# A change to a kernel

A Trainium2 kernel in raw Bass. Each change is traced through the code before it is run; then its result is given, and at the end why.

## The inputs

From the reference program:

~~~python
kernel_name = 'mk_flamingo_gated_d4_seqx_r8_6b1b33'
~~~

The reference program's inputs, by name, type and shape:

~~~text
x: float32 [4, 256, 256]
ctx_2048: float32 [4, 512, 256]
mask_BxS2_ik0: int32 [4, 512]
mask_BxS2_bk0: bool [4, 512]
g_xattn: float32 [4]
g_ffn: float32 [4]
L0_xattn_Wq: float32 [256, 256]
L0_xattn_bq: float32 [256]
L0_xattn_Wk: float32 [256, 256]
L0_xattn_bk: float32 [256]
L0_xattn_Wv: float32 [256, 256]
L0_xattn_bv: float32 [256]
L0_xattn_Wo: float32 [256, 256]
L0_xattn_bo: float32 [256]
L0_xattn_ln_gamma: float32 [256]
L0_xattn_ln_beta: float32 [256]
L0_xattn_residual_scale: float32 []
L0_ffn_gate_w: float32 [8, 256]
L0_ffn_w_gate: float32 [8, 256, 176]
L0_ffn_w_up: float32 [8, 256, 176]
L0_ffn_w_down: float32 [8, 176, 256]
L0_ffn_shgate_w: float32 [256]
L0_ffn_shw_gate: float32 [256, 352]
L0_ffn_shw_up: float32 [256, 352]
L0_ffn_shw_down: float32 [352, 256]
L1_ffn_router_w: float32 [256, 8]
L1_ffn_shared_gate: float32 [256, 256]
L1_ffn_shared_up: float32 [256, 256]
L1_ffn_shared_down: float32 [256, 256]
L1_ffn_w_gate: float32 [8, 256, 128]
L1_ffn_w_up: float32 [8, 256, 128]
L1_ffn_w_down: float32 [8, 128, 256]
L2_xattn_wq: float32 [256, 256]
L2_xattn_bq: float32 [256]
L2_xattn_wkv: float32 [512, 256]
L2_xattn_bkv: float32 [512]
L2_xattn_wp: float32 [256, 256]
L2_xattn_bp: float32 [256]
L2_ffn_up_weight: float32 [1024, 256]
L2_ffn_down_weight: float32 [256, 1024]
L2_ffn_up_scale: float32 [1024]
L2_ffn_down_scale: float32 [256]
L2_ffn_output_scale: float32 [1]
L3_xattn_context_lens: int32 [1]
L3_xattn_Wq: float32 [256, 256]
L3_xattn_bq: float32 [256]
L3_xattn_gq: float32 [256]
L3_xattn_Wk: float32 [256, 256]
L3_xattn_bk: float32 [256]
L3_xattn_gk: float32 [256]
L3_xattn_Wv: float32 [256, 256]
L3_xattn_bv: float32 [256]
L3_xattn_Wk_img: float32 [256, 256]
L3_xattn_bk_img: float32 [256]
L3_xattn_gk_img: float32 [256]
L3_xattn_Wv_img: float32 [256, 256]
L3_xattn_bv_img: float32 [256]
L3_xattn_Wo: float32 [256, 256]
L3_xattn_bo: float32 [256]
L3_ffn_gate_w: float32 [16, 256]
L3_ffn_w1: float32 [16, 352, 256]
L3_ffn_w2: float32 [16, 256, 176]
L3_ffn_shared_w1: float32 [704, 256]
L3_ffn_shared_w2: float32 [256, 352]
~~~

## The kernel

This version passes the check below. Parts that the changes do not touch are left out, as marked.

~~~python
from contextlib import ExitStack
import numpy as np
import concourse.bass as bass
from concourse import mybir
F32 = mybir.dt.float32
F32R = mybir.dt.float32r
I32 = mybir.dt.int32
U8 = mybir.dt.uint8
ACT = mybir.ActivationFunctionType
ALU = mybir.AluOpType
AX = mybir.AxisListType
P = 128
# ... lines 13 to 36 left out
UNITS = [f["E"] * f["H"] + f["HS"] if f else 1024 for f in FFN]
TILES = [-(-u // P) for u in UNITS]
# ... lines 39 to 44 left out
RAWS = 4
# ... lines 46 to 92 left out
SENDS = {2: [("kw", 14), ("qw", 18)], 3: [("kw", 15), ("qw", 15)]}
# ... lines 94 to 254 left out
class Plan:
    def __init__(self, blk):
# ... lines 257 to 275 left out
        self.bank, self.before, self.left = {}, {}, {}
        turn = {}
        early = [st for n, some in led.items() if n < TILES[blk - 1] + 2 for st in some]
# ... lines 279 to 305 left out
        last = {}
# ... lines 307 to 312 left out
def flamingo(nc, a, out):
# ... lines 314 to 344 left out
    ff_raw = at("ff_raw", PREG, [P, RAWS, BW])
    ff_wh = at("ff_wh", PREG + RAWS * BW * 4, [P, 2, BW], F32R)
    ff_wl = at("ff_wl", PREG + (RAWS + 2) * BW * 4, [P, 2, 3 * D], F32R)
# ... lines 348 to 434 left out
    wm = {f: [nc.dram_tensor(f"weights_out{f}{h}", (TILES[f], RUNS, HALF), F32, kind="Internal").ap() for h in range(2)]
# ... lines 436 to 478 left out
    def passes(eng, dst, lhs, rhs, start=True, stop=True, groups=KC):
# ... lines 480 to 550 left out
        def add_bias(eng, dst, mat, m=P, stop=True):
# ... lines 552 to 769 left out
        def act(eng, between={}):
# ... lines 771 to 900 left out
        def pool_root(eng, n, src, dst, width, times=None):
# ... lines 902 to 907 left out
        def pool(eng, between={}):
# ... lines 909 to 986 left out
        def dve(eng, between={}):
# ... lines 988 to 1260 left out
        def sp(eng, first_weights, between={}):
# ... lines 1262 to 1289 left out
    def counts(f, kind):
        n = 2 * TILES[f]
# ... lines 1292 to 1299 left out
        if kind in ("f_d0", "f_d1", "f_d2", "f_d3"):
            return len(range(int(kind[3]), n, RAWS))
        if f == 2:
            return 0
        if kind in ("d_fw0", "d_fw1"):
            return TILES[f]
# ... lines 1306 to 1317 left out
    class Part:
        def __init__(self, f):
            self.f, self.sign = f, f == 2
            self.E, self.K = (0, 0) if self.sign else (FFN[f]["E"], FFN[f]["K"])
# ... lines 1322 to 1352 left out
        def turned_hi(self, eng, h, c, bank):
            self.w(eng, "f_xt", KC * h + c + 1)
            then(eng.activation(self.tensors["xh"][h][:, c, :], psum[:, bank, :], ACT.Copy), "f_hi")
            if h == 0 and c == 1 and not self.sign:
                eng.wait_ge(sems["d_gate"], 16 * (ROUTED.index(self.f) + 1))
                then(eng.activation(gate_hi[:, :, :], gate_raw[:, :, :], ACT.Copy), "f_gh")
        def turned_lo(self, eng, h, c, bank):
# ... lines 1360 to 1362 left out
            if h == 0 and c == 1 and not self.sign:
# ... lines 1364 to 1433 left out
    def feed_forward(f):
        part = ff_parts[f]
        blocks = a[f"ff{f}"]
        sign = f == 2
        tiles = TILES[f]
        N = 2 * tiles
        ff = part.tensors
        ff_s, ff_w, ff_hh, ff_hl = ff["s"], ff["w"], ff["hh"], ff["hl"]
        def raw(n):
            return ff["first"][n] if n < 2 else ff_raw[:, n % RAWS, :]
        def product(slot):
            return psum[:, (GATE_BANKS if sign else UP_BANKS)[slot], :]
        w = part.w
        at = {n: list(names) for n, names in HOOKS[f].items()}
        for n, some in LEADS.get(f + 1, {}).items():
            assert n <= N - 2 and (n >= tiles + 2 or all(st[0] != "ln" for st in some))
# ... lines 1450 to 1455 left out
        def half_of(some):
            return some // tiles
# ... lines 1458 to 1463 left out
        def program(eng, body, does):
            hooks = hooked(eng, does)
            for n in range(2, N):
                body(n)
                if n < N - 1:
                    hooks.get(n, lambda: None)()
        def pe(eng, heads=None, lead=None):
            def gate(n, slot, h):
                w(eng, "f_w1h" if sign else "f_w1r", n + 1)
                w(eng, "f_hr" if sign else "f_sw", n - 1)
                lhs = [wcols(ff_wh, BG, slot)] + ([] if sign else [wcols(ff_wl, BG, slot)])
# ... lines 1475 to 1481 left out
            def down(n, slot, h, first=False):
                w(eng, "f_w2h" if sign else "f_w2r", n + 1)
                w(eng, "f_hr", n + 1)
                c0 = SD if sign else BD
                rhs = [lambda c: ff_wh[:, slot, c0:c0 + D]]
                if not sign:
# ... lines 1488 to 1509 left out
            if not sign:
# ... lines 1511 to 1515 left out
            if not sign:
# ... lines 1517 to 1520 left out
            def body(n):
                h, slot = half_of(n), n % 2
                if n == tiles:
                    w(eng, "f_lo", 2 * KC)
                gate(n, slot, h)
                if n == tiles + 2 and f + 1 in LEADS:
# ... lines 1527 to 1530 left out
                down(n - 2, slot, half_of(n - 2), first=n in (2, tiles + 2))
                if not sign:
                    up(n, slot, h)
            program(eng, body, does)
            for n in (N - 2, N - 1):
                down(n, n % 2, 1)
        def landings(n):
            return 16 * (ff_before(f, f"f_d{n % RAWS}") + n // RAWS + 1)
        def loaded(eng, n):
            eng.wait_ge(sems[f"d_fu{n % RAWS}"], landings(n))
        def loaded_down(eng, n):
            eng.wait_ge(sems[f"d_fd{n % RAWS}"], landings(n))
        def act(eng, heads=None, lead=None):
            def half_hi(n, slot):
                if n == 0:
                    w(eng, "f_w2h" if sign else "f_w2r", 2)
# ... lines 1547 to 1549 left out
            def split_up(n, slot):
                loaded(eng, n)
                if sign:
# ... lines 1553 to 1560 left out
            def split_down(n, slot):
                loaded_down(eng, n)
                w(eng, "f_dd", n - 1)
                c0 = SD if sign else BD
                then(eng.activation(ff_wh[:, slot, c0:c0 + D], raw(n)[:, c0:c0 + D],
                                    ACT.Sign if sign else ACT.Copy), "f_w2h")
# ... lines 1567 to 1580 left out
            if not sign:
# ... lines 1582 to 1587 left out
            def body(n):
                slot = n % 2
                if n < N - 1:
                    split_up(n + 1, 1 - slot)
                half_hi(n - 1, 1 - slot)
                if not sign:
# ... lines 1594 to 1596 left out
            half_hi(N - 1, (N - 1) % 2)
        def pool(eng, heads=None, lead=None, extra=None):
# ... lines 1599 to 1609 left out
            if sign:
# ... lines 1611 to 1621 left out
            def body(n):
                if n < N - 1:
# ... lines 1624 to 1626 left out
        def dve(eng, heads=None, lead=None):
# ... lines 1628 to 1646 left out
            def add(e, h):
                w(e, "f_dd", tiles * (h + 1))
                if sign:
                    e.wait_ge(sems["d_down"], 16)
                for t in range(4 * h, 4 * h + 4):
                    xt_ = x[:, t, :]
                    if sign:
# ... lines 1654 to 1657 left out
                    then(ins, "f_acc")
            does = {"clear": lambda e: part.clear(e),
                    "statistics": lambda e, h: part.statistics(e, h), "normal": lambda e, h: part.normalize(e, h),
                    "halves": lambda e, h: [part.turned_lo(e, h, c, B1 + c) for c in range(KC)],
                    "route": lambda e, h, p: part.route(e, h, p, B1),
                    "add": add,
                    "late": lambda e, *name: heads.late(*name), "lead": lambda e, n: lead.lead(n), "mem": lambda e, name: lead(name)}
            hooks = hooked(eng, does)
            hooks.get(-1, lambda: None)()
            hooks.get(0, lambda: None)()
            if sign:
                relu(0, 0)
                relu(1, 1)
                half_lo(0, 0)
            else:
                weighted(0, 0)
                gated(0, 0)
                weighted(1, 1)
                half_lo(0, 0)
                gated(1, 1)
            hooks.get(1, lambda: None)()
            def body(n):
                slot = n % 2
                half_lo(n - 1, 1 - slot)
                if sign:
                    relu(n, slot)
                else:
                    weighted(n, slot)
                    gated(n, slot)
            program(eng, body, does)
            half_lo(N - 1, (N - 1) % 2)
            add(eng, 1)
            w(eng, "f_acc", T)
        pieces = ((0, SD), (SD, SW)) if sign else ((0, BD), (BD, BW))
        def load_tile(eng, n):
            slot = n % RAWS
            for name, free, (c0, c1) in zip("ud", ("f_w1h", "f_w2h") if sign else ("f_w1r", "f_w2r"), pieces):
                if n >= 2 + RAWS:
                    w(eng, free, n - RAWS + 1)
                elif n > 1:
                    if f != 1:
                        attention_over(eng, f, "o_full")
                    if n >= RAWS:
                        eng.wait_ge(sems[f"d_f{name}{slot}"], landings(n - RAWS))
                eng.dma_start(raw(n)[:, c0:c1], blocks[bass.ds(n % tiles, 1), :, c0:c1].rearrange(
                    "one p c -> p (one c)")).then_inc(sems[f"d_f{name}{slot}"], 16)
        def sp_first(eng, first, last):
            for n in range(first, last):
                load_tile(eng, n)
        def weights_out(eng, h):
            spec, ends = FFN[f], RUNS * tiles
            runs = wm[f][h].rearrange("t g c -> (t g) c")
            e0, each = spec["HS"] // RUN if SHARED_FIRST[f] else 0, spec["H"] // RUN
            e1 = e0 + spec["E"] * each
            w(eng, "f_cth", h + 1)
            src = combine[h][0:spec["E"], :].rearrange("e (one c) -> e one c", one=1)
            eng.dma_start(runs[e0:e1, :].rearrange("(e g) c -> e g c", g=each),
                          src.to_broadcast([spec["E"], each, HALF])).then_inc(sems["d_wm"], 16)
            s0, s1 = (0, e0) if e0 else (e1, ends)
            src = combine[h][spec["E"]:spec["E"] + 1, :].rearrange("e (one c) -> e one c", one=1)
            eng.dma_start(runs[s0:s1, :].rearrange("(one g) c -> one g c", one=1),
                          src.to_broadcast([1, s1 - s0, HALF])).then_inc(sems["d_wm"], 16)
        ones = 2 if SHARED_FIRST.get(f) else 0
        def load_weights(eng, n):
            slot, h = n % 2, half_of(n)
            w(eng, "f_sw", n - 1)
            if n % tiles < ones:
                eng.dma_start(ff_w[:, slot, :], a["one"].to_broadcast([P, HALF])).then_inc(sems[f"d_fw{slot}"], 16)
                return
            if n % tiles == ones:
                eng.wait_ge(sems["d_wm"], weights_written(f, h))
            src = wm[f][h][bass.ds(n % tiles, 1), :, :].rearrange("one g (r c) -> (one g) r c", r=1)
            eng.dma_start(ff_w[:, slot, :], src.to_broadcast([RUNS, RUN, HALF])).then_inc(sems[f"d_fw{slot}"], 16)
        def sp_weights(eng):
            if f != 1:
                eng.wait_ge(sems["st_full"], before_attention("st_full", f) + UNITS_OF_BATCH * (B - 1))
            for n in range(ones):
                load_weights(eng, n)
            weights_out(eng, 0)
            for n in range(ones, 2):
# ... lines 1738 to 1751 stand in the diff
            wait(eng, "c_xn", b + 1)
            wait(eng, "c_lo", b)
            for c in range(KC):
                for qt in range(QT):
                    last = eng.transpose(psum[:, turned_bank(b), c * S + qt * P:c * S + (qt + 1) * P],
                                         xn[:, qt, c * P:(c + 1) * P], ident)
            then(last, "c_xt")
        def scores(i):
            b, qt = divmod(i, QT)
            wait(eng, "c_lo", b + 1)
            wait(eng, "c_pn", i - 1)
            dst = psum[:, 4 + i % 2, :]
            passes(eng, dst, [lambda c: xt_hi[:, c, qt * P:(qt + 1) * P],
                              lambda c: xt_lo[:, c, qt * P:(qt + 1) * P]],
                   [lambda c: ctx_hi[:, c, b * M:(b + 1) * M], lambda c: ctx_lo[:, c, b * M:(b + 1) * M]],
                   stop=False)
            wait(eng, "c_mr", 1)
            then(eng.matmul(dst, half_rows[:, b % 2, :], mask_row[:, b // 2, :], start=False, stop=True,
                            skip_group_check=True), "c_sf")
        def turn_p(i):
            wait(eng, "c_pn", i + 1)
            wait(eng, "c_tl", i - 1)
            for kt in range(KT):
                last = eng.transpose(psum[:, 6 + i % 2, kt * P:(kt + 1) * P],
                                     pn[:, i % 2, kt * P:(kt + 1) * P], ident)
            then(last, "c_tf")
        def weigh(i):
            b = i // QT
            wait(eng, "q_sc", 1)
            wait(eng, "c_tl", i + 1)
            wait(eng, "c_cnl", b + 1)
            wait(eng, "c_x", i - 1)
            then(passes(eng, psum[:, i % 2, 0:D],
                        [lambda c: pt_hi[:, i % 2, c, :], lambda c: pt_lo[:, i % 2, c, :]],
                        [lambda c: cn_hi[:, b % 2, c, :], lambda c: cn_lo[:, b % 2, c, :]],
                        groups=KT), "c_pv")
        def ahead(name):
            if name == "diag":
                ff_wait(eng, 0, "f_acc", 4)
                eng.wait_ge(sems["q_int"], 1)
                for m in range(2):
                    for c in range(KC):
                        for r in range(2):
                            last = eng.transpose(psum[:, m, c * D + r * P:c * D + (r + 1) * P],
                                                 w2_nat[:, m, r, c * P:(c + 1) * P], ident)
                    then(last, "q_t")
            elif name == "spread":
                eng.wait_ge(sems["q_tc"], 2)
                eng.wait_ge(sems["q_diag"], 1)
                for j in range(4):
                    for half in range(2):
                        last = eng.matmul(psum[:, 0, j * P:(j + 1) * P], half_rows[:, half, :].bitcast(F32),
                                          w2_diag[:, j, :], start=half == 0, stop=half == 1, skip_group_check=True)
                then(last, "q_sp")
            elif name == "turn":
                turn_x(0)
        def main():
            eng.wait_ge(sems["f_acc"], T)
            for i in range(T + 2):
                if i < T:
                    scores(i)
                if i % 2 and (i + 1) // 2 < B:
                    turn_x((i + 1) // 2)
                if 1 <= i <= T:
                    turn_p(i - 1)
                if i >= 2:
                    weigh(i - 2)
                for name, *_ in MEMORY_HOOKS.get(i, ()):
                    if name == "turn":
                        for c in range(KC):
                            ff_parts[1].turn(eng, 0, c, 2 + c)
        return ahead, main
    def turned_bank(b):
        return 3 if b else 1
    def memory_act(eng):
        def x_hi(b):
            wait(eng, "c_xt", b + 1)
            then(eng.activation(xt_hi[:, :, :].rearrange("p c t -> p (c t)"), psum[:, turned_bank(b), :], ACT.Copy),
                 "c_hi")
        def context_hi(b):
# ... lines 1832 to 1963 left out
                                           ALU.subtract), "c_tl")
                    j = (i - 1) % 2
                    inv = small[:, 4 + j:5 + j]
                    wait(eng, "c_pn", i)
                    wait(eng, "c_x", i - 2)
                    dl(eng.reciprocal(inv, small[:, 2 * j + 1:2 * j + 2]))
                    b = (i - 1) // QT
                    dl(eng.tensor_tensor(inv, inv, small[:, 8 + b:9 + b], ALU.mult))
                if i in (3, 5):
                    context_lo((i + 1) // 2)
                if i >= 2:
                    t = i - 2
                    wait(eng, "c_pv", t + 1)
                    then(eng.scalar_tensor_tensor(x[:, t, :], psum[:, t % 2, 0:D], small[:, 4 + t % 2:5 + t % 2],
                                                  x[:, t, :], ALU.mult, ALU.add), "c_x")
                if b1 < B and i % 2 == 0:
                    normalize(b1)
                for name, *_ in MEMORY_HOOKS.get(i, ()):
                    if name == "clear":
                        ff_parts[1].clear(eng)
                    elif name == "statistics":
                        wait(eng, "c_x", 4)
                        ff_parts[1].statistics(eng, 0)
                    elif name == "normal":
                        ff_parts[1].normalize(eng, 0)
                    elif name == "halves":
                        for c in range(KC):
                            ff_parts[1].turned_lo(eng, 0, c, 2 + c)
            wait(eng, "c_x", T)
        return ahead, main
    attend = {blk: attention(blk) for blk in (0, 2, 3)}
    ff = [feed_forward(f) for f in range(4)]
    block = ctx.enter_context(nc.Block())
    @block.sync
    def _(eng):
        def load(dst, src, name):
            eng.dma_start(dst, src).then_inc(sems[name], 16)
        def spread_row(dst, src, name):
            load(dst, src.rearrange("(one n) -> one n", one=1).to_broadcast([P, D]), name)
        x_rows = a["x"].rearrange("(b t p) n -> b p t n", p=P, t=QT)
        def context_and_tokens(b):
            load(ct_raw[b][:, :, :], a["ctx_t"][:, :, b * M:(b + 1) * M], f"d_ct{b}")
            load(x[:, QT * b:QT * (b + 1), :], x_rows[b], f"d_x{b}")
        def more():
            spread_row(rows[:, 0, :], a["L0_xattn_ln_gamma"], "d_rows0")
            spread_row(rows[:, 1, :], a["L0_xattn_ln_beta"], "d_rows0")
            spread_row(rows[:, R3_KI, :], a["L3_xattn_gk_img"], "d_rows3a")
            spread_row(rows[:, R3_MIX, :], a["L3_xattn_gk"], "d_rows3a")
        load(w_raw[:, WK], a["w0"][:, WK], "d_w01")
        load(ident_raw[:, :], a["ident"], "d_ident")
        load(consts[:, :], a["consts"], "d_ident")
        load(bias_c[:, :], a["bias_cols"], "d_ident")
        load(x[:, 0:QT, :], x_rows[0], "d_x0")
        load(ct_raw[0][:, :, :], a["ctx_t"][:, :, 0:M], "d_ct0")
        load(w_raw[:, WQ], a["w0"][:, WQ], "d_w00")
        context_and_tokens(1)
        load(w_raw[:, WV], a["w0"][:, WV], "d_w02")
        load(keep_rows, a["text_at"], "d_bias")
        eng.wait_ge(sems["z_done"], 1)
        for i, r in enumerate((0, 32, 64, 96)):
            load(bias_raw[r:r + 1, :, :], a["biases"][i // 2:i // 2 + 1, :, :], "d_bias")
        def rest():
            context_and_tokens(2)
            context_and_tokens(3)
            load(w_raw[:, WO], a["w0"][:, WO], "d_w03")
        def rows_of_queries():
            for b in range(B):
                src = a["aug_q"].rearrange("r (one c) -> r one c", one=1)
                load(qd[b, :, 2].rearrange("m r j c -> r m (j c)"), src.to_broadcast([HD, 2, NP * S]), "d_aq")
        load(gate_raw[:, :, :], a["gate0"], "d_gate")
        def heads(blk, first_weights, *between):
            return attend[blk][4](eng, first_weights, *between)
        def loads_and_sends(block_, first, last, run, sends):
            for name, n in sends:
                block_[4](eng, first, n)
                run.send(name)
                first = n + 1
            if first <= last:
                block_[4](eng, first, last)
        heads(0, ff[0][5], {("qw", 0): rest, ("qw", 1): more, ("qw", 3): rows_of_queries}).main()
# ... lines 2044 to 2050 stand in the diff
        cn_rows = a["ctx"].rearrange("(b t p) n -> b p t n", p=P, t=KT)
        for i, m in enumerate((WK, WV)):
            load(w_raw[:, m], a["w2"][:, m - 1], "d_w2")
            ff[0][4](eng, 8 + i, 8 + i)
        eng.wait_ge(sems["beta_used"], B)
        spread_row(rows[:, 0, :], a["L2_xattn_bq"], "d_rows2")
        spread_row(rows[:, 1, :], a["L2_xattn_bp"], "d_rows2")
        ff[0][4](eng, 10, 11)
        for b in range(2):
            load(cn_raw[:, b], cn_rows[b], f"d_cn{b}")
            ff[0][4](eng, 12 + b, 12 + b)
        load(mask_u8[:, :, :], a["mask_row"].to_broadcast([P, B, M]), "d_mask1")
        ff[0][4](eng, 14, 2 * TILES[0] - 1)
        for b in range(2, B):
# ... lines 2065 to 2071 stand in the diff
        load(rows[0:1, R3_MIX, :], a["L3_xattn_gk_img"].rearrange("(one n) -> one n", one=1), "d_rows3a")
        for m in (WKI, WVI):
            load(w_raw[:, m], a["w3"][:, m], f"d_w3{m}")
        ff[1][6](eng)
        heads2 = heads(2, ff[2][5])
        loads_and_sends(ff[1], 4, 2 * TILES[1] - 1, heads2, SENDS[2])
        heads2.main()
# ... lines 2079 to 2085 stand in the diff
        attention_over(eng, 2, "wo_done")
        eng.wait_ge(sems["bp_used"], B)
        spread_row(rows[:, R3_K, :], a["L3_xattn_gk"], "d_rows3")
        spread_row(rows[:, R3_Q, :], a["L3_xattn_gq"], "d_rows3")
        for i, m in enumerate((WQ, WO)):
            load(w_raw[:, m], a["w3"][:, m], f"d_w3{m}")
            ff[2][4](eng, 8 + i, 8 + i)
        heads3 = heads(3, ff[3][5])
        loads_and_sends(ff[2], 10, 2 * TILES[2] - 1, heads3, SENDS[3])
        ff_wait(eng, 1, "f_gl", 1)
# ... lines 2096 to 2102 stand in the diff
            eng.wait_ge(sems["f_acc"], 3 * T + t + 1)
            load(out_rows[t], x[:, t, :], "d_out")
        eng.wait_ge(sems["d_out"], 16 * T)
    @block.gpsimd
    def _(eng):
        eng.memset(half_neg[:, :], -0.5)
        zero_stack(eng, qst[1])
        zero_stack(eng, kst[1])
        def start():
            eng.wait_ge(sems["xn_done"], 1)
            then(eng.memset(bias_raw[:, :, :], 0.0), "z_done")
            for dst, src in ((mask_i[:, :], a["mask_keys"]), (lens_i[:, :], a["lens"].to_broadcast([P, 1])),
                             (g_all[:, :], a["gates"].to_broadcast([P, 8])),
                             (scal[:, 0:1], a["residual_scale"].to_broadcast([P, 1])),
                             (scal[:, 1:2], a["output_scale"].to_broadcast([P, 1]))):
                eng.dma_start(dst, src).then_inc(sems["d_small"], 16)
            link(eng, "pool", eng.memset(values[:, :, :, :], 0.0))
            for buf in range(2):
                one = values[:, buf, 0:4, 0:NH * VW].rearrange("p s (h c) -> p s h c", c=VW)[:, :, :, HD]
                eng.memset(one, 1.0)
            eng.wait_ge(sems["d_ident"], 48)
            for buf in range(2):
                mixed = values[:, buf, 4, 0:NH * VW].rearrange("p (h c) -> p h c", c=VW)[:, :, HD]
                ins = eng.tensor_copy(mixed, not_img[:, 2:3].to_broadcast([P, NH]))
            then(ins, "v_init")
            eng.wait_ge(sems["v_init"], 1)
        heads0, heads2, heads3 = attend[0][2](eng, {("ln", 0): start}), attend[2][2](eng), attend[3][2](eng)
        heads0.main()
        def split(m, done):
            link(eng, "pool", eng.tensor_copy(w_hi[:, m], w_raw[:, m]))
            then(eng.tensor_tensor(w_lo[:, m], w_raw[:, m], w_hi[:, m].bitcast(F32), ALU.subtract), done)
        def weights2(i):
            eng.wait_ge(sems["d_w2"], 32)
            split((WK, WV)[i], "w2_l")
        def weights3(mats):
            for m in mats:
                eng.wait_ge(sems[f"d_w3{m}"], 16)
                split(m, "w3_l")
        ahead, memory = memory_pool(eng)
        ff[0][2](eng, heads0, ahead, weights2)
        memory()
        eng.wait_ge(sems["c_pv"], T)
        zero_stack(eng, qst[FIRST_BUFFER[2]])
        ff[1][2](eng, None, heads2)
        heads2.main()
        weights3((WK, WKI, WV, WVI))
        ff[2][2](eng, heads2, heads3, lambda _: weights3((WQ, WO)))
        heads3.main()
        ff[3][2](eng, heads3)
    @block.scalar
    def _(eng):
        def w_part(m):
            eng.wait_ge(sems[f"d_w0{m}"], 16)
            then(eng.activation(w_hi[:, m], w_raw[:, m], ACT.Copy), "w0_h")
        def context(b):
            eng.wait_ge(sems[f"d_ct{b}"], 16)
            then(eng.activation(ctx_hi[:, :, b * M:(b + 1) * M], ct_raw[b][:, :, :], ACT.Copy), "ct_h")
        def values_matrix():
            context(1)
            w_part(WV)
            eng.wait_ge(sems["d_bias"], 80)
            then(eng.activation(bias[:, :, :], bias_raw[:, :, :], ACT.Copy), "bias_h")
            eng.wait_ge(sems["v_init"], 1)
        def others():
            context(2)
            context(3)
            eng.wait_ge(sems["d_small"], 16 * 5)
            then(eng.activation(g_all[:, :], g_all[:, :], ACT.Tanh), "g_tanh")
        def last():
            w_part(WO)
        w_part(WK)
        context(0)
        w_part(WQ)
        eng.wait_ge(sems["d_ident"], 48)
        heads0 = attend[0][1](eng, {("qe", 0): values_matrix, ("sc", 0, 3): others, ("sc", 0, 7): last})
        heads2, heads3 = attend[2][1](eng), attend[3][1](eng)
        heads0.main()
        ahead, memory = memory_act(eng)
        ff[0][1](eng, heads0, ahead)
        memory()
        ff[1][1](eng, None, heads2)
        heads2.main()
        ff[2][1](eng, heads2, heads3)
# ... lines 2186 to 2188 left out
    def _(eng):
# ... lines 2190 to 2241 left out
        heads0, heads2, heads3 = attend[0][3](eng, between), attend[2][3](eng), attend[3][3](eng)
# ... lines 2243 to 2246 left out
        ff[1][3](eng, None, heads2)
        heads2.main()
        ff[2][3](eng, heads2, heads3)
# ... lines 2250 to 2252 left out
    def _(eng):
        eng.wait_ge(sems["ones_done"], 6)
        heads0, heads2, heads3 = (attend[blk][0](eng) for blk in (0, 2, 3))
# ... lines 2256 to 2259 left out
        ff[1][0](eng, None, heads2)
        heads2.main()
        ff[2][0](eng, heads2, heads3)
# ... lines 2263 to 2265 left out
def kernel(**inputs):
# ... lines 2267 to 2271 left out
    def tiles_of(f, gate, up, down):
        n, spec = TILES[f], FFN[f]
# ... lines 2274 to 2346 left out
    arrays["ff2"] = np.concatenate([
        up.reshape(KC, P, TILES[2], P).transpose(2, 1, 0, 3).reshape(TILES[2], P, D),
        v["L2_ffn_up_scale"].reshape(TILES[2], P, 1), down.reshape(TILES[2], P, D)], 2)
# ... lines 2350 to 2360 left out
~~~

## The check

Each version is built for the chip and then run in the instruction-level simulator with its race detector on. The run must end, and the outputs must be finite and agree with the reference within bounds. A version can fail by a data race, a semaphore race, a deadlock, NaN or inf, wrong values, a read of memory that it has not written, or a refusal by the build. The simulator fills memory that was never written with NaN and refuses most reads of bytes that still belong to an earlier tile.

## Change 1, to the kernel above

~~~diff
--- before.py
+++ after.py
@@ -1738,14 +1738,17 @@
                 load_weights(eng, n)
         def sp(eng, first, last):
             for n in range(first, last + 1):
-                load_tile(eng, n)
-                if not sign:
-                    if n == tiles + 1:
-                        weights_out(eng, 1)
-                    load_weights(eng, n - 2)
+                if n >= 2 + RAWS:
+                    load_tile(eng, n)
+                if sign:
+                    continue
+                if n > 4:
+                    load_weights(eng, n - 3)
+                if n == tiles + 2:
+                    weights_out(eng, 1)
             if last == N - 1 and not sign:
-                load_weights(eng, N - 2)
-                load_weights(eng, N - 1)
+                for n in range(N - 3, N):
+                    load_weights(eng, n)
         return pe, act, pool, dve, sp, sp_first, sp_weights
     def memory_pe(eng):
         def turn_x(b):
@@ -2044,7 +2047,7 @@
         eng.wait_ge(sems["aug_done"], 1)
         load(kept, keep_rows, "d_kept")
         ff[0][6](eng)
-        ff[0][5](eng, 2, 4)
+        ff[0][5](eng, 2, 2 + RAWS)
         load(w2_nat[:, :, :, :], a["w2_nat"], "d_w2n")
         ff[0][4](eng, 4, 7)
         attention_over(eng, 0, "wo_done")
@@ -2065,7 +2068,7 @@
             eng.wait_ge(sems["c_cnl"], b - 1)
             load(cn_raw[:, b % 2], cn_rows[b], f"d_cn{b % 2}")
         eng.wait_ge(sems["f_acc"], T)
-        ff[1][5](eng, 0, 4)
+        ff[1][5](eng, 0, 2 + RAWS)
         ff_wait(eng, 0, "f_gl", 1)
         load(gate_raw[:, :, :], a["gate1"], "d_gate")
         eng.wait_ge(sems["d_rows3a"], 32)
@@ -2079,7 +2082,7 @@
         attention_over(eng, 2, "v_done")
         for m in (WK, WV):
             load(w_raw[:, m], a["w3"][:, m], f"d_w3{m}")
-        ff[2][5](eng, 2, 4)
+        ff[2][5](eng, 2, 2 + RAWS)
         attention_over(eng, 2, "dt_done")
         spread_row(down_row[:, :], a["L2_ffn_down_scale"], "d_down")
         ff[2][4](eng, 4, 7)
@@ -2096,7 +2099,7 @@
         load(gate_raw[:, :, :], a["gate3"], "d_gate")
         heads3.main()
         ff[3][6](eng)
-        ff[3][5](eng, 2, 4)
+        ff[3][5](eng, 2, 2 + RAWS)
         ff[3][4](eng, 4, 2 * TILES[3] - 1)
         out_rows = out.rearrange("(t p) n -> t p n", p=P)
         for t in range(T):
~~~

### Trace

1. The hunks in order.
 - `sp`: `load_tile` only for n >= 6 (2 + RAWS, RAWS = 4). The weight load trails by 3 instead of 2, `weights_out(eng, 1)` moves from n = tiles + 1 to tiles + 2, and the tail loads N-3..N-1. Touches `ff_raw`, `ff_w`, `wm`, d_fu*, d_fd*, d_fw*, d_wm.
 - Block 0: `ff[0][5](eng, 2, 2 + RAWS)` issues tiles 2..5 ahead of `w2_nat`.
 - Block 1: tiles 0..5 are issued after `f_acc >= T`.
 - Block 2: tiles 2..5 are issued before the `dt_done` wait.
 - Block 3: tiles 2..5 are issued before `ff[3][4]`.

2. Is every tile loaded exactly once? The edited calls of `sp_first` cover 2..5 (0..5 for f = 1). `sp` starts at 4, skips 4 and 5, and loads from 6. Block 2 calls `sp` with 4..7, 8, 9, 10..15, so 6..15 are loaded. No gap, no repeat.

3. Is every weight tile loaded once? `sp_weights` gives 0 and 1. In `sp`, n = 5 gives 2, n = 6 gives 3, n = 7 gives 4, and n = N-1 gives N-4; the tail gives N-3, N-2, N-1. Splitting into several calls does not matter, since the tail needs `last == N - 1`. Complete.

4. `weights_out(eng, 1)` against its readers. At n = tiles+2 the order is load_weights(tiles-1), then weights_out. load_weights(tiles) comes at n = tiles+3, and `if n % tiles == ones` still waits on d_wm before the first read of `wm[f][1]`. When `ones` is 2, tiles and tiles+1 read a["one"] only. The wait on `f_cth` h+1 = 2 now comes with more tiles and weights already issued than before, so this wait becomes easier to meet.

5. Do the early tiles overwrite a live slot within a block? Tiles 0 and 1 sit in `ff["first"]`, so tile 4 (slot 0) and tile 5 (slot 1) are the first users of those `ff_raw` slots in the block. `eng.wait_ge(sems[f"d_f{name}{slot}"], landings(n - RAWS))` makes tile 4 wait for tile 0's full 16. The Trainium skill's DMA page says two DMAs in flight on one semaphore can fill each other's count; this line prevents it. Tile 6 waits f_w1r and f_w2r >= 3 (f_w1h and f_w2h in the sign block), so tile 2 has been split. Sound.

6. Could slots 0 and 1 alias attention buffers that free later than slots 2 and 3? The printed guard is `attention_over(eng, f, "o_full")` for every n > 1. In block 3 tile 4 already followed tile 3 with no further wait. Tile 5, however, used to sit behind load_weights(2) and its f_sw >= 1, and block 2's tiles 4 and 5 behind `dt_done`. The buffers at PREG are left out. Slot 1 lies between slots that were already written under o_full (slot 2 in all of blocks 0, 2 and 3), which makes a private alias less likely, but nothing printed settles it. In block 1 slots 2 and 3 were already written straight after f_acc >= T.

7. Does the steady loop on the sync queue still make progress? At load_tile(n) weights are issued up to n-4. The wait is for tile n-4 to be split, its up part in ACT's `body(n-5)` and its down part in `body(n-4)` behind half_hi(n-5), and split_down waits f_dd >= n-5, which is down(n-6). All of that needs weights up to about n-5. Then load_weights(n-3) waits f_sw >= n-4, i.e. weighted(n-5). With n = 12: weights to 8 issued, tile 8 split, then weight 9 waits weighted(7). The plain loop does not lock.

8. The sends are interleaved in this same queue: `block_[4](eng, first, n)` and then `run.send(name)`, with `SENDS = {2: [("kw", 14), ("qw", 18)], ...}`, unchanged. What is issued when "kw" is sent in ff[1]? Before: tiles to 14 and, at n = 14, load_weights(12). After: tiles to 14 and load_weights(11). Weight 12 now stands behind the send.

9. Which work does that send depend on? Its body is left out, but it sends block 2's "kw", a result of the lead stages run inside ff[1]. The assert `n >= tiles + 2 or all(st[0] != "ln" ...)` must be read precisely: it says a stage entry before tiles + 2 must contain no "ln". So it bounds "ln" stages from below, not the others. Thus block 2's layer norm runs at hook tiles + 2 or later.

10. How big is tiles for f = 1? `("qw", 18)` asks for tile 18, so N >= 19 and TILES[1] >= 10. Block 2's layer norm is therefore at hook n >= 12. Stages without "ln" may be earlier, but queries made from x need its normalisation first. That x is only final for half 0 after `add`, which waits f_dd for `tiles` down products, that is PE's body(tiles+1).

11. Can hook 12 run with weights only to 11? `program` runs `body(n)` before `hooks.get(n)`. DVE's body(12) is half_lo(11), `weighted(12, slot)`, gated(12). weighted(12) needs `ff_w` tile 12, which is d_fw0's next landing. So any DVE part of a stage at hook 12 needs weight 12. PE and ACT reach hook 12 without it: gate(12) waits f_sw >= 11, and half_hi(11) needs only gated(11). ACT's hook 13 needs half_hi(12), hence weight 12 again.

12. Does the chain to "kw" include DVE at 12 or more, or ACT at 13 or more? The Trainium skill says GpSimd cannot access PSUM, so a low part taken from PSUM would fall to DVE or ACT. DVE's `does` also holds a "lead" entry. Under the old code the send at 14 allowed DVE exactly to hook 12 and ACT to hook 13; if the "kw" chain includes block 2's layer norm, that fits ten tiles with no spare step. If the keys need DVE's hook 12, then with weight 12 held back the sync queue would wait in the send for keys, the keys for that hook, and that hook for a DMA queued behind the send. The same shift applies to "qw": weights to 15 instead of 16. The table of stages and the send's waits are left out, so the cycle is probable but not shown line by line.

13. Weighing. The tile moves, the weight count and the routing order close; slot 1's earlier write rests on an unseen layout. The weak place is the unchanged `SENDS` against a weight queue that lags one step more, where a stage at hook 12 meets weight 12 behind the send. The forecast is a hang in ff[1]; a pass remains possible if the stages before the "kw" send need no DVE step at 12.

Verdict before the run: it deadlocks (chance of passing: 42 in 100).

### Result

The version deadlocked.

~~~text
DeadlockException: Deadlock detected!
simulate(): machine quiescent with 11 timeline(s) still parked — deadlock:
  Core 0: SP waits for DVE, DVE waits for SP.
  Core 0: SP is stuck at I-514 (DMACopy, kernel.py:1263): lo_done (Sem104) is 23 and must be >= 24. DVE I-5814 (TensorTensor, kernel.py:1071) would add 1, but comes 4 instructions after I-5808, where DVE is stuck; 36 more instructions would add to it.
  Core 0: DVE is stuck at I-5808 (EventSemaphore, just before kernel.py:1633): d_fw0 (Sem210) is 352 and must be >= 368. SP I-521 (DMACopy, kernel.py:1730) would add 16, but comes 4 instructions after I-514, where SP is stuck; 26 more instructions would add to it.
  Core 0: PE is stuck at I-10558 (EventSemaphore, just before kernel.py:484): f_w1r (Sem141) is 46 and must be >= 47. PL I-1361 (TensorTensor, kernel.py:1601) would add 1, but comes 1 instruction after I-1359, where PL is stuck; 51 more instructions would add to it.
  Core 0: ACT is stuck at I-2922 (EventSemaphore, just before kernel.py:1549): f_hm (Sem136) is 44 and must be >= 
~~~

## Trying a fix

Steps 8 to 12 found this kind of cycle: SP's send at I-514 needs `lo_done` 24, DVE at I-5808 needs `d_fw0` 368, and SP's I-521 stands behind the send. Moving both `SENDS[2]` positions one later restores their order against weights; `SENDS[3]` runs in sign block 2, without weights.

~~~diff
--- before.py
+++ after.py
@@ -91,5 +91,5 @@
          11: [("tk", 0, 1), ("te", 0, 1), ("kw", 0), ("lm", 0)], 12: [("xt", 0), ("xe", 0)],
          13: [("q", 0)], 14: [("sq", 0, 2), ("ms", 0, 2), ("kk", 0, 2), ("tq", 0), ("qe", 0)]}}
-SENDS = {2: [("kw", 14), ("qw", 18)], 3: [("kw", 15), ("qw", 15)]}
+SENDS = {2: [("kw", 15), ("qw", 19)], 3: [("kw", 15), ("qw", 15)]}
 MEMORY_HOOKS = {5: [("clear",), ("statistics", 0)], 7: [("normal", 0)], 8: [("turn", 0), ("halves", 0)]}
 UNITS_OF_BATCH = 2 * NH
~~~

Weights 12 and 16 again precede the "kw" and "qw" sends, as before the change, so DVE can produce the awaited parts. Tiles 15 and 19 now also precede them; they wait only for tiles 11 and 15 to be split, likely before any use of the sent data. An end of ff[1] at tile 19 would move the tail weights too. The unseen layout under the early tiles of blocks 2 and 3 remains a risk; a pass is likelier. Chance of passing: 79 in 100.

The patched version passed the check.

The run confirms that moving the two `SENDS[2]` positions breaks the cycle; it was not run on a chip. The patch cures the fault and keeps the change's early tiles and the trail of 3. What it gives up is that tiles 15 and 19, and with tile 19 the tail weights, no longer follow the sends. The other place to mend is the lag in `sp`. That tiles 11 and 15 are split before any use of the sent data was a guess at left-out lines.

## Why change 1 failed

The deciding rule comes from the code and the message: a wait at the head of SP's stream holds back every DMA issued behind it. `loads_and_sends` runs `block_[4](eng, first, n)`, then `run.send(name)`. Before the change `load_weights(eng, n - 2)` had issued weight 12 ahead of the first send and 16 ahead of the second. The trail of 3 puts them behind the sends, and at the send that is stuck DVE needs the held weight before it can raise `lo_done`. A chip would hang too (not run): the Trainium skill's page on debugging hangs names unsatisfiable semaphore waits as a cause.

The trace in hindsight. The forecast was right. Steps 8 and 11 decided it and hold; step 12 has the right kind of cycle, but the send that is stuck is "qw", with weight 16, not "kw" with weight 12. Step 6 words its guard too widely: the code calls `attention_over(eng, f, "o_full")` only for n = 2 to 5 and only where `f != 1`. Step 7 gives the split to ACT alone; `load_tile` waits `f_w1r` here, and the message shows the Pool engine (PL) raising it.

The link from send to DVE, and the ten tiles with "no spare step", rested on left-out lines. The result confirms the link through `lo_done`; it does not show the tile count. With the input shapes it does settle which send was stuck: "kw" fits if `TILES[0]` is 16, "qw" if it is 14, and 8 experts of 176 plus 352 shared units, 1760 in tiles of 128, make it 14, so it was "qw".

Step 6's doubt about the early tiles is not this fault. The patched version keeps `ff[2][5](eng, 2, 2 + RAWS)` and its fellows, and the simulator accepted them.

To carry over. When a change makes one load stream lag further on a queue that also carries waiting sends at fixed indices, recount which loads are issued before each send and whether the send's producer needs one that now stands behind it.
